# A change to a kernel

A Trainium2 kernel in raw Bass. Each change is traced through the code before it is run; then its result is given, and at the end why.

## The inputs

From the reference program:

~~~python
kernel_name = 'mk_seq_postln_d1_jaxref_r8_9094c1'
~~~

The reference program's inputs, by name, type and shape:

~~~text
L0_attn_x: float32 [2, 512, 512]
L0_attn_in_proj_w: float32 [18560, 512]
L0_attn_conv_w: float32 [10240, 1, 4]
L0_attn_conv_b: float32 [10240]
L0_attn_dt_bias: float32 [128]
L0_attn_A_log: float32 [128]
L0_attn_D: float32 [128]
L0_attn_norm_w: float32 [8192]
L0_attn_out_proj_w: float32 [512, 8192]
L0_ffn_lora_A: float32 [8, 16, 512]
L0_ffn_lora_B: float32 [8, 512, 16]
L0_ffn_W: float32 [512, 512]
L0_ffn_bias: float32 [512]
L0_ffn_lora_weights: float32 [8]
~~~

## The kernel

This version passes the check below. Parts that the changes do not touch are left out, as marked.

~~~python
import concourse.bass as bass
from concourse import mybir
from contextlib import ExitStack
F32 = mybir.dt.float32
F32R = mybir.dt.float32r
ALU = mybir.AluOpType
ACT = mybir.ActivationFunctionType
AX = mybir.AxisListType
P = 128
BATCH, SEQ, HID = 2, 512, 512
TOK = BATCH * SEQ
KC = HID // P
HEADS, HD, NST, GROUPS, TAPS = 128, 64, 128, 8, 4
INTER = HEADS * HD
CHUNKS = TOK // P
CPB = CHUNKS // BATCH
UNITS = 2 * GROUPS
UH = HEADS // UNITS
UT = UH * HD // P
GW = INTER // GROUPS
EPS = 1e-5
BLK = 32
BY_DVE = frozenset([(0, 3), (0, 5)])
BY_POOL = frozenset([(0, 4)])
TURNED = sorted(BY_DVE | BY_POOL)
HALVES = (slice(0, HID // 2), slice(HID // 2, HID))
TILE_GATE, TILE_HS, TILE_B, TILE_C, TILE_DT = 0, INTER // P, 2 * INTER // P, 2 * INTER // P + GROUPS, 2 * INTER // P + 2 * GROUPS
WORK = [
    [[("G1", 0, (1,)), ("G1", 1, (1,))], [("G1", 2, (1,)), ("G1", 3, (1,))], [("H", 0, (0, 1))], [("H", 1, (0, 1))],
     [("H", 2, (0, 1))], [("H", 3, (0, 1))], [("G0", 0, (0,)), ("G0", 1, (0,))], [("G0", 2, (0,)), ("G0", 3, (0,))]],
    [[("G1", 0, (1,)), ("G1", 1, (1,))], [("G1", 2, (1,)), ("G1", 3, (1,)), ("B", 0, (0, 1))],
     [("C", 0, (0, 1))], [("H", 0, (0, 1))], [("H", 1, (0, 1))], [("H", 2, (0, 1)), ("G0", 0, (0,))],
     [("H", 3, (0, 1)), ("G0", 1, (0,))], [("G0", 2, (0,)), ("G0", 3, (0,))]],
]
FIRST = [("DT", 0, (0, 1)), ("B", 0, (0, 1)), ("G0", 0, (0,)), ("C", 0, (0, 1)), ("G0", 1, (0,)), ("H", 0, (0, 1)),
         ("H", 1, (0, 1)), ("H", 2, (0, 1)), ("H", 3, (0, 1)), ("G0", 2, (0,)), ("G0", 3, (0,))]
class Tile:
    def __init__(self, kind, j, batches, n, item, e):
        self.kind, self.j, self.batches, self.n, self.item, self.e = kind, j, batches, n, item, e
def _tiles(work, e):
    out, n, item = [], 0, 0
    for step_e, chunk, (kind, j, batches) in work:
        out.append((step_e, chunk, Tile(kind, j, batches, n, item, step_e)))
        n, item = n + 1, item + len(batches)
    return out, n, item
_pro, PRE_TILES, PRE_ITEMS = _tiles([(1, 7, w) for w in FIRST], 1)
PROLOGUE = [t for _, _, t in _pro]
_all, GRP_TILES, GRP_ITEMS = _tiles([(e, c, w) for e in range(2) for c in range(8) for w in WORK[e][c]], 0)
STEP_TILES = [[[t for te, tc, t in _all if (te, tc) == (e, c)] for c in range(8)] for e in range(2)]
LOOP_TILES = [t for _, _, t in _all]
BANKS = 3
assert PRE_ITEMS % BANKS == 0 and GRP_ITEMS % BANKS == 0 and GRP_TILES % 2 == 0
WO_LOADS = {STEP_TILES[0][4][0].n: (0, 1, (0, 1, 2, 3)), STEP_TILES[1][4][0].n: (1, 0, (0, 1)), 2: (0, 0, (2, 3))}
def wait(eng, sem, value):
    if not (isinstance(value, int) and value <= 0):
        eng.wait_ge(sem, value)
def bcast(ap, at, n):
    dims = [list(d) for d in ap.ap]
    return bass.AP(tensor=ap.tensor, offset=ap.offset, ap=dims[:at] + [[0, n]] + dims[at:])
def mixer_ffn_kernel(nc, x_t, x_tok, w_t, unit_chan, group_chan, dt_bias, a_log, wo_t,
                     ffn_w, lora_a, lora_b, lora_w, ffn_bias, eye, upper, out):
    ctx = ExitStack()
    with ctx:
        def sb(name, shape, dt=F32):
            return ctx.enter_context(nc.sbuf_tensor(name, shape, dt))
        def sem(name):
            return ctx.enter_context(nc.semaphore(name))
        def pair(name):
            return [sem(f"{name}{i}") for i in range(2)]
        acum_d = nc.dram_tensor("acum_d", (CHUNKS, HEADS, P), F32, kind="Internal").ap()
        eacum_d = nc.dram_tensor("eacum_d", (CHUNKS, 2, HEADS // 2, P), F32, kind="Internal").ap()
        elast_d = nc.dram_tensor("elast_d", (HEADS, CHUNKS), F32, kind="Internal").ap()
        turned_d = nc.dram_tensor("turned_d", (2, UT, BLK, UT * P), F32, kind="Internal").ap()
        tok_d = nc.dram_tensor("tok_d", (P, UNITS, 3 * CHUNKS * UH), F32, kind="Internal").ap()
# ... lines 75 to 78 left out
        c_new = sb("c_new", [P, TOK])
# ... lines 80 to 122 left out
        proj = [ctx.enter_context(nc.psum_tensor(f"proj{i}", [P, SEQ], F32)) for i in range(BANKS)]
        p_hid = ctx.enter_context(nc.psum_tensor("p_hid", [P, UH, HD], F32))
        p_yd = ctx.enter_context(nc.psum_tensor("p_yd", [P, UT, P], F32))
        p_st = ctx.enter_context(nc.psum_tensor("p_st", [P, 512], F32))
        p_out = ctx.enter_context(nc.psum_tensor("p_out", [P, HID], F32))
        p_misc = ctx.enter_context(nc.psum_tensor("p_misc", [P, 512], F32))
# ... lines 129 to 133 left out
        w_hi_ready, w_lo_ready = sem("w_hi_ready"), sem("w_lo_ready")
        wo_hi_ready, wo_lo_ready = sem("wo_hi_ready"), sem("wo_lo_ready")
        proj_ready = sem("proj_ready")
        proj_free = [sem(f"proj_free{i}") for i in range(BANKS)]
        tap3_done, tap2_done, tap1_done = sem("tap3_done"), sem("tap2_done"), sem("tap1_done")
        hs_ready, b_ready, c_ready = sem("hs_ready"), sem("b_ready"), sem("c_ready")
        hid_ready, xdt_ready, xd_ready = sem("hid_ready"), sem("xdt_ready"), sem("xd_ready")
        blocks_turned, blocks_stored, x_here, dt_blk_ready = sem("blocks_turned"), sem("blocks_stored"), sem("x_here"), sem("dt_blk_ready")
# ... lines 142 to 172 left out
        G = GROUPS - 1
        FFN_BANK = lambda t: proj[1 + t % 2][:]
        LAST_BANKS = (FFN_BANK(CHUNKS - 1), p_hid[:].rearrange("p a b -> p (a b)"))
        block = ctx.enter_context(nc.Block())
        def step(g, e, c):
            return g * 16 + (8 * e + c)
        def carried(g, e, c):
            return g * 12 + (6 * e + 3 * (c // CPB) + c % CPB)
        def updates(g, e, c):
            return g * 12 + (6 * e + 3 * (c // CPB) + min(c % CPB + 1, 3))
        def bslot(c):
            return c - c // CPB
        def decays(g, e, c):
            return g * 8 + (4 * e + 2 * (c // CPB) + min(c % CPB, 2))
        def after(e, c):
            return (0, e, c + 1) if c < 7 else ((0, 1, 0) if e == 0 else (1, 0, 0))
        def ahead(e, c, n):
            k = 8 * e + c + n
            return k // 16, k % 16 // 8, k % 8
        def dslot(c):
            return 0 if c % 2 else 1 + c // 2 % 2
        def decay_round(g, e, c):
            return 8 * g + (4 * e + c // 2 + 1) if c % 2 else 4 * g + (2 * e + c // 4 + 1)
        def turn_n(g, e, c):
            return g * len(TURNED) + (TURNED.index((e, c)) + 1)
        def hid_n(g, e, c):
            return g * (16 - len(TURNED)) + sum(1 for k in range(8 * e + c + 1) if (k // 8, k % 8) not in TURNED)
        def turn_at(g, e, c, last):
            o, te, tc = ahead(e, c, 2)
            return (g + o, te, tc) if (te, tc) in TURNED and not (last and o) else None
        def tile_n(g, t):
            return t.n if g is None else g * GRP_TILES + (PRE_TILES + t.n)
        def item_n(g, t, i):
            return t.item + i if g is None else g * GRP_ITEMS + (PRE_ITEMS + t.item + i)
        def bank(t, i):
            return (t.item + i) % BANKS
        def bank_use(g, t, i):
            k = (t.item + i) // BANKS + 1
            return k if g is None else g * (GRP_ITEMS // BANKS) + (PRE_ITEMS // BANKS + k)
        def conv_n(g, t, i):
            if g is None:
                return sum(2 for s in PROLOGUE if s.kind in "BCH" and s.n < t.n) + i + 1
            before = sum(2 for s in LOOP_TILES if s.kind in "BCH" and s.n < t.n)
            return g * (2 * (2 * UT + 2)) + (2 * (UT + 2) + before + i + 1)
        def unit_of(g, t):
            if g is None:
                return 0
            return 2 * g + (t.e if t.kind == "G1" else t.e + 1)
        def uslot_of(t):
            return t.e if t.kind == "G1" else 1 - t.e
        def wslot(g, t):
            return (t.n if g is None else PRE_TILES + t.n) % 2
        def tiles_of(e, c, last):
            return [t for t in STEP_TILES[e][c] if not (last and e == 1 and t.kind != "G1")]
        def split_after(e, c, i, last):
            n = STEP_TILES[e][c][i].n + 2
            off, t = divmod(n, GRP_TILES)
            t = LOOP_TILES[t]
            if last and (off or (t.e == 1 and t.kind != "G1")):
                return None
            return off, t
        def groups(body):
            for g in range(GROUPS):
                body(g, g == GROUPS - 1)
        def raw_round(g, t):
            return t.n // 2 + 1 if g is None else g * (GRP_TILES // 2) + ((PRE_TILES + t.n) // 2 + 1)
        def wo_src(j):
            return wo_raw[:, j, :] if j < 2 else c_new[:, (j - 2) * HID:(j - 1) * HID]
        def chan_count(g, t):
            if g is None:
                return 16
            return 48 * g + (32 if t.e == 0 else 80)
        def free_w(eng, g, t):
            seq = PROLOGUE if g is None else LOOP_TILES
            k = t.n - 2
            if k >= 0:
                eng.wait_ge(proj_ready, item_n(g, seq[k], len(seq[k].batches) - 1) + 1)
            elif g is not None:
                if g == 0:
                    p = PROLOGUE[k]
                    eng.wait_ge(proj_ready, item_n(None, p, len(p.batches) - 1) + 1)
                else:
                    p = LOOP_TILES[k]
                    eng.wait_ge(proj_ready, item_n(g - 1, p, len(p.batches) - 1) + 1)
        def load_unit(q, u, slot):
            q.dma_start(tok[:, slot].rearrange("p a b c -> p (a b c)"),
                         tok_d[:, bass.ds(u, 1), :].rearrange("p o n -> p (o n)")).then_inc(unit_loaded[slot], 16)
            load_elast(q, u, slot)
        def load_elast(q, u, slot):
            src = elast_d[bass.ds(u * UH, UH), :].rearrange("a b -> (a b)")
            q.dma_start(elast[:, slot].rearrange("p a b -> p (a b)"),
                         bass.AP(tensor=src.tensor, offset=src.offset, ap=[[0, P], [1, UH * CHUNKS]])).then_inc(unit_loaded[slot], 16)
        def load_channels(q, u, slot):
            q.dma_start(uch[:, slot, :], unit_chan[bass.ds(u, 1)].rearrange("o p n -> p (o n)")).then_inc(unit_loaded[slot], 16)
        def load_group(q, g):
            q.dma_start(gch[:].rearrange("p a b -> p (a b)"),
                         group_chan[bass.ds(g, 1)].rearrange("o p n -> p (o n)")).then_inc(group_loaded, 16)
        def load_decay(q, g, e, c):
            wait(q, yd_ready, step(g, e, c) - (1 if c % 2 else 3))
            src = acum_d[c, (2 * g + e) * UH:(2 * g + e + 1) * UH, :]
            q.dma_start(decay[:, dslot(c)].rearrange("p a b -> p (a b)"),
                        bass.AP(tensor=src.tensor, offset=src.offset, ap=[[0, P], [1, UH * P]])).then_inc(decay_loaded[dslot(c)], 16)
        def load_eac(q, g, e, c):
            wait(q, dh_ready, 0 if step(g, e, c) == 1 else step(g, e, c))
            for h2 in range(2):
                src = eacum_d[c, h2, (2 * g + e) * UT:(2 * g + e + 1) * UT, :]
                q.dma_start(eac[h2 * HD:(h2 + 1) * HD].rearrange("p a b -> p (a b)"),
                             bass.AP(tensor=src.tensor, offset=src.offset,
                                     ap=[[0, HD], [1, UT * P]])).then_inc(eac_loaded, 16)
        @block.sync
        def _(sp):
            def store_blocks(g, e, c):
                n = turn_n(g, e, c)
                sp.wait_ge(blocks_turned, n)
                wait(sp, x_here, 64 * (n - 2))
                sp.dma_start(turned_d[n % 2].rearrange("i a n -> (i a) n"),
                             x_blk[:].rearrange("p q j b -> p (q j b)")).then_inc(blocks_stored, 16)
            def load_blocks(g, e, c):
                n = turn_n(g, e, c)
                sp.wait_ge(blocks_stored, 16 * n)
                wait(sp, x_here, 64 * (n - 1))
                wait(sp, xdt_ready, step(g, e, c) - 1)
                for q in range(UT):
                    sp.dma_start(x_tok_sb[q * BLK:(q + 1) * BLK, n % 2].rearrange("a i j b -> a i (j b)"),
                                 turned_d[n % 2, :, :, q * P:(q + 1) * P].rearrange("i a n -> a i n")).then_inc(x_here, 16)
            def load_w(g, t):
                n = tile_n(g, t) - 1
                if g is None and t.n < 2:
                    n = 0
                wait(sp, w_hi_ready, n)
                wait(sp, w_lo_ready, n)
                sp.dma_start(raw[:, wslot(g, t), :], w_src(g, t)).then_inc(raw_loaded[wslot(g, t)], 16)
            def load_wo(g, e, j):
                n = (2 * g + (e - 1)) * UT + (j + 1)
                wait(sp, wo_hi_ready, n)
                wait(sp, wo_lo_ready, n)
                sp.dma_start(wo_src(j), wo_t[bass.ds((2 * g + e) * UT + j, 1)].rearrange("o p n -> p (o n)")
                             ).then_inc(wo_loaded[j], 16)
            def w_src(g, t):
                if t.kind == "DT":
                    at = TILE_DT
                elif t.kind in "BC":
                    at = {"B": TILE_B, "C": TILE_C}[t.kind] + (0 if g is None else g + 1)
                else:
                    at = (TILE_HS if t.kind == "H" else TILE_GATE) + unit_of(g, t) * UT + t.j
                return w_t[bass.ds(at, 1)].rearrange("o p n -> p (o n)")
            load_w(None, PROLOGUE[0])
            for b in range(BATCH):
                for k in range(KC):
                    sp.dma_start(x_raw[:, k, b * SEQ:(b + 1) * SEQ], x_t[:, k, b * SEQ:(b + 1) * SEQ]).then_inc(x_loaded[b][k], 16)
                if b == 0:
                    load_w(None, PROLOGUE[1])
            for t in PROLOGUE[2:9]:
                load_w(None, t)
            sp.wait_ge(scanned, 2)
            sp.dma_start(acum_d.rearrange("c h l -> h c l"), sc[2].rearrange("h (c l) -> h c l", c=CHUNKS)).then_inc(acum_stored, 16)
# ... lines 329 to 334 left out
            load_decay(sp, 0, 0, 0)
            load_w(None, PROLOGUE[9])
            load_decay(sp, 0, 0, 1)
            load_w(None, PROLOGUE[10])
            sp.wait_ge(eacum_stored, 48)
            load_eac(sp, 0, 0, 1)
            for slot in range(2):
                sp.wait_ge(unit_loaded[slot], 16)
                load_elast(sp, slot, slot)
            load_w(0, LOOP_TILES[0])
            sp.wait_ge(c_ready, 2)
            for j in range(UT):
                load_wo(0, 0, j)
            sp.wait_ge(tok_laid, 4)
            sp.wait_ge(dt_laid, 1)
            sp.dma_start(tok_d.rearrange("p u n -> p (u n)"),
                         tok_all.rearrange("p u q c h -> p (u q c h)")).then_inc(toks_stored, 16)
            load_w(0, LOOP_TILES[1])
            load_decay(sp, 0, 0, 2)
            def load_tile(g, t, last):
                if last and t.e == 1 and t.kind != "G1":
                    return
                load_w(g, t)
                if t.n in WO_LOADS:
                    off, we, js = WO_LOADS[t.n]
                    if not (last and off) and (g + off, we) != (0, 0):
                        for j in js:
                            load_wo(g + off, we, j)
            load_tile(0, LOOP_TILES[2], False)
            load_tile(0, LOOP_TILES[3], False)
            sp.wait_ge(toks_stored, 16)
            sp.wait_ge(tok_here, 1)
            def body(g, last):
                for e in range(2):
                    for c in range(8):
                        o1, e1, c1 = ahead(e, c, 1)
                        if c1 % CPB and not (last and o1) and (g, e, c) != (0, 0, 0):
                            load_eac(sp, g + o1, e1, c1)
                        od, ed, cd = ahead(e, c, 2 if c % 2 else 4)
                        if not (last and od):
                            load_decay(sp, g + od, ed, cd)
                        turned = turn_at(g, e, c, last)
                        if turned:
                            store_blocks(*turned)
                        tiles = tiles_of(e, c, last)
                        for i, t in enumerate(tiles):
                            off, n = divmod(t.n + 4, GRP_TILES)
                            if not (last and off):
                                load_tile(g + off, LOOP_TILES[n], last)
                            if i == 0 and turned:
                                load_blocks(*turned)
                        if not tiles and turned:
                            load_blocks(*turned)
                        if g == 0 and e == 0:
                            sp.dma_start(acc[:, c, :], x_tok[:, c, :]).then_inc(acc_loaded, 16)
                        if c == 7 and not last:
                            load_channels(sp, 2 * g + (e + 2), e)
                            load_unit(sp, 2 * g + (e + 2), e)
                        if e == 0 and c == 4 and not last:
                            load_group(sp, g + 1)
                        if last and (e, c) == (0, 7):
                            for dst, src in ((ffn_w_sb, ffn_w), (lora_a_sb, lora_a), (lora_b_sb, lora_b),
                                             (bias_sb, bass.AP(tensor=ffn_bias.tensor, offset=0, ap=[[0, P], [1, HID]])),
                                             (lw[:], lora_w)):
                                sp.dma_start(dst, src).then_inc(ffn_loaded, 16)
            groups(body)
            for t in range(CHUNKS):
                if t < CHUNKS - 1:
                    sp.wait_ge(normed, t + 1)
                else:
                    sp.wait_ge(last_normed, 1)
                sp.dma_start(out[t], acc[:, t, :]).then_inc(stored, 16)
            sp.wait_ge(stored, 16 * CHUNKS)
        @block.tensor
        def _(pe):
            def project(g, t):
                n = tile_n(g, t)
                ws = wslot(g, t)
                pe.wait_ge(w_hi_ready, n + 1)
                pe.wait_ge(w_lo_ready, n + 1)
                for i, b in enumerate(t.batches):
                    dst = proj[bank(t, i)]
                    wait(pe, proj_free[bank(t, i)], bank_use(g, t, i) - 1)
                    cols = slice(b * SEQ, (b + 1) * SEQ)
                    for k in range(KC):
                        if t.kind == "DT":
                            pe.wait_ge(x_lo_ready, KC * i + k + 1)
                        nc.tensor.matmul(dst[:], w_hi[:, ws, k, :], x_hi[:, k, cols], start=(k == 0), stop=False)
                        nc.tensor.matmul(dst[:], w_hi[:, ws, k, :], x_lo[:, k, cols], start=False, stop=False)
                        mm = nc.tensor.matmul(dst[:], w_lo[:, ws, k, :], x_hi[:, k, cols], start=False, stop=(k == KC - 1))
                    mm.then_inc(proj_ready, 1)
            def front(g, e, c):
                u = 2 * g + e
                if (e, c) not in TURNED:
                    wait(pe, xdt_ready, step(g, e, c))
                    if c == 0 or c == CPB:
                        pe.wait_ge(hs_ready, 8 * u + (8 if c else 7 if u else 4))
                    for j in range(UT):
# ... lines 433 to 435 left out
                if e == 0:
                    if c % CPB == 0:
                        pe.wait_ge(b_ready, 2 * g + 2)
                        pe.wait_ge(c_ready, 2 * g + 2)
                    wait(pe, cb_taken, 8 * g + c)
                    wait(pe, var_taken, 8 * g - 2 + min(c, 2))
# ... lines 442 to 468 left out
            def carried_out(g, e, c):
                pe.wait_ge(state_ready, updates(g, e, c - 1))
                for j in range(UT):
                    mm = nc.tensor.matmul(p_st[:, j * P:(j + 1) * P],
                                          state[:, 2 * j:2 * j + 2, :].rearrange("p a b -> p (a b)"),
                                          cT[:, c * P:(c + 1) * P], start=True, stop=True)
                mm.then_inc(yoff_ready, 1)
            def norm_sum(g, c, last):
                pe.wait_ge(sqs_ready, step(g, 1, c) + 1)
                pe.wait_ge(cb_taken, 8 * g + (8 if c < 6 or last else c + 3))
                wait(pe, var_taken, 8 * g + c)
                if last:
                    nc.tensor.matmul(p_misc[:, 2 * P:2 * P + 1], sqs[:, c, :], ones[:], start=True, stop=False)
                mm = nc.tensor.matmul(p_misc[:, 2 * P:2 * P + 1], last_sqs(c) if last else sqs[:, c, :], ones[:], start=not last, stop=True)
                mm.then_inc(var_ready, 1)
            def to_tokens(n, src):
                banks = [p_hid[:].rearrange("p a b -> p (a b)"), p_yd[:].rearrange("p a b -> p (a b)")]
                for h in range(2):
                    if n == 2:
                        pe.wait_ge(dt_turned, h + 1)
                    else:
                        wait(pe, tok_laid, n + h - 3)
                    for i in range(4):
                        mm = nc.tensor.transpose(banks[h][:, i * P:(i + 1) * P], src[:, (4 * h + i) * P:(4 * h + i + 1) * P], ident[:])
                    mm.then_inc(pe_pre, 1)
# ... lines 494 to 498 left out
                        if tile.kind == "G1" and tile.e == 1:
# ... lines 500 to 503 left out
            def turn(t):
                pe.wait_ge(centred, t + 1)
                wait(pe, yt_copied, t)
                for k in range(KC):
                    mm = nc.tensor.transpose(proj[0][:, k * P:(k + 1) * P], acc[:, t, k * P:(k + 1) * P], ident[:])
                mm.then_inc(ln_turned, 1)
            def ffn(t, between=None):
                pe.wait_ge(w_folded, KC)
                wait(pe, ffn_sum, t - 1)
                pe.wait_ge(yt_copied, t + 1)
                for k in range(KC):
                    if k == 2 and between is not None:
                        turn(between)
                    mm = nc.tensor.matmul(FFN_BANK(t), yT(t)[:, k, :], ffn_w_sb[:, k, :], start=(k == 0), stop=(k == KC - 1))
                mm.then_inc(ffn_out, 1)
            def last_ffn():
                t = CHUNKS - 1
                wait(pe, ffn_sum, t - 1)
                pe.wait_ge(yt_copied, t + 1)
                for bank_of, cols in zip(LAST_BANKS, HALVES):
                    for k in range(KC):
                        mm = nc.tensor.matmul(bank_of[:, cols], yT(t)[:, k, :], ffn_w_sb[:, k, cols], start=(k == 0), stop=(k == KC - 1))
                    mm.then_inc(ffn_out, 1)
            def running_sums():
                for h, psum in enumerate((p_st, p_out)):
                    pe.wait_ge(dt_turned, h + 1)
                    for i in range(4):
                        c = 4 * h + i
                        mm = nc.tensor.matmul(psum[:, i * P:(i + 1) * P], sc[1][:, c * P:(c + 1) * P], tri[:], start=True, stop=True)
                    mm.then_inc(summed, 1)
# ... lines 534 to 624 left out
        def _(act):
            def split_hi(g, t):
                s = wslot(g, t)
                act.wait_ge(raw_loaded[s], 16 * raw_round(g, t))
                free_w(act, g, t)
                nc.scalar.activation(w_hi[:, s].rearrange("p a b -> p (a b)"), raw[:, s, :], ACT.Copy).then_inc(w_hi_ready, 1)
            def drain_proj(g, t, items=(0, 1)):
                for i, b in enumerate(t.batches):
                    if i not in items:
                        continue
                    act.wait_ge(proj_ready, item_n(g, t, i) + 1)
                    src = proj[bank(t, i)][:]
                    u, us = unit_of(g, t), uslot_of(t)
                    cols = slice(b * SEQ, (b + 1) * SEQ)
                    if t.kind in ("G0", "G1"):
                        wait(act, gated, 8 * u if t.kind == "G1" else 8 * u - 4)
                        nc.scalar.activation(gate[:, b, t.j, :], src, ACT.Silu).then_inc(proj_free[bank(t, i)], 1)
                        continue
                    if t.kind == "H":
                        wait(act, gated, 8 * u - 8)
                        dst, w, bias = hs[:, us, t.j, cols], conv_w(us, t.j, 3), conv_w(us, t.j, 4)
                        act.wait_ge(unit_loaded[us], chan_count(g, t))
                    else:
                        k = "BC".index(t.kind)
                        if t.kind == "C":
                            wait(act, c_ready, 0 if g is None else 2 * g + 2)
                            wait(act, wo_lo_ready, 0 if g is None else (2 * g + 2) * UT)
                        dst, w, bias = (bT, c_new)[k][:, cols], gch[:, k, 3:4], gch[:, k, 4:5]
                        act.wait_ge(group_loaded, 16 if g is None else 16 * g + 32)
                    nc.scalar.activation(dst, src, ACT.Identity, scale=w, bias=bias).then_inc(tap3_done, 1)
            def silus(g, tiles, items=(0, 1)):
                for t in tiles:
                    for i, b in enumerate(t.batches):
# ... lines 658 to 666 left out
                        else:
                            nc.scalar.activation(cT[:, cols], c_new[:, cols], ACT.Silu).then_inc(c_ready, 1)
            def lookahead(g, e, c, i, last):
                nxt = split_after(e, c, i, last)
                if nxt:
                    split_hi(g + nxt[0], nxt[1])
            def wo_split_hi(g, e, js):
                for j in js:
                    act.wait_ge(wo_loaded[j], 32 * g + 16 * (e + 1))
                    wait(act, out_ready, step(g, e, 0))
                    nc.scalar.activation(wo_hi[:, j, :], wo_src(j), ACT.Identity,
                                         scale=norm_w(e, j)).then_inc(wo_hi_ready, 1)
            def centre(t):
                act.wait_ge(mean_ready, t + 1)
                nc.scalar.activation(acc[:, t, :], acc[:, t, :], ACT.Identity, bias=minus_mean[:, 0, t:t + 1]).then_inc(centred, 1)
            def normalize(t):
                act.wait_ge(shift_ready, t + 1)
                nc.scalar.activation(acc[:, t, :], acc[:, t, :], ACT.Identity, scale=rstd[:, 1, t:t + 1],
                                     bias=shift[:, t:t + 1]).then_inc(normed, 1)
            def copy_turned(t):
                act.wait_ge(ln_turned, t + 1)
                wait(act, ffn_out, t - 1)
                nc.scalar.activation(yT(t), proj[0][:].rearrange("p (k l) -> p k l", k=KC),
                                     ACT.Copy).then_inc(yt_copied, 1)
            def last_skip(c):
                act.wait_ge(hs_ready, 16 * G + 16)
                for j in range(UT):
                    ins = nc.scalar.activation(dh[:, j, :], hs[:, 1, j, c * P:(c + 1) * P], ACT.Identity, scale=d_skip(1)[:, j:j + 1])
                ins.then_inc(dskip_done if c % CPB else dh_ready, 1)
            def gaps(g, e, c):
                act.wait_ge(decay_loaded[dslot(c)], 16 * decay_round(g, e, c))
                if c == 0 and not (2 * g + e == 0):
                    act.wait_ge(unit_loaded[e], 48 * g + 32)
                for h in range(UH):
                    ins = nc.scalar.activation(decay[:, dslot(c), h, :], decay[:, dslot(c), h, :], ACT.Relu, scale=-1.0,
                                               bias=tok[:, e, 0, c, h:h + 1])
                ins.then_inc(gap_ready, 1)
            def high_gated(s):
                wait(act, out_ready, s)
                nc.scalar.activation(g_hi[:].rearrange("p a b -> p (a b)"), y[:].rearrange("p a b -> p (a b)"),
                                     ACT.Copy).then_inc(ghi_ready, 1)
            def save_half(g, c):
                act.wait_ge(out_ready, step(g, 0, c) + 1)
                wait(act, out_added, 8 * g - 7 + c)
                nc.scalar.activation(half[:, c, :], p_out[:], ACT.Copy).then_inc(half_saved, 1)
            def exps(c):
                nc.scalar.activation(decay[:, dslot(c)], decay[:, dslot(c)], ACT.Exp, scale=-1.0).then_inc(exp_ready, 1)
            def lay_tokens(n, q):
                banks = [p_hid[:].rearrange("p a b -> p (a b)"), p_yd[:].rearrange("p a b -> p (a b)")]
                for h in range(2):
                    act.wait_ge(pe_pre, 2 * n + h + 1)
                    nc.scalar.activation(tok_all[:, :, q, 4 * h:4 * h + 4, :].rearrange("p u c h -> p c u h"),
                                         banks[h].rearrange("p (c u h) -> p c u h", c=4, u=UNITS),
                                         ACT.Copy).then_inc(tok_laid, 1)
# ... lines 721 to 774 left out
            drain_proj(None, PROLOGUE[8], (0,))
            silus(None, PROLOGUE[5:9], (0,))
            drain_proj(None, PROLOGUE[8], (1,))
            drain_proj(None, PROLOGUE[9])
            act.wait_ge(gap_ready, 1)
            exps(0)
            gaps(0, 0, 1)
            act.wait_ge(gap_ready, 2)
            exps(1)
            act.wait_ge(w_lo_ready, PRE_TILES + 1)
            split_hi(0, LOOP_TILES[1])
            drain_proj(None, PROLOGUE[10])
            def body(g, last):
                for e in range(2):
                    for c in range(8):
                        s = step(g, e, c)
                        off, ne, ncn = after(e, c)
                        tiles = tiles_of(e, c, last)
                        if e == 1 and c == 7 and not last:
                            act.wait_ge(yoff_ready, carried(g, 1, 7))
                            silus(g, [t for t in LOOP_TILES if t.kind == "C"])
                        if tiles:
                            drain_proj(g, tiles[0])
# ... lines 798 to 812 left out
                        else:
# ... lines 814 to 816 left out
                            if not (last and o2):
                                exps(c2)
                        late = c == 1 or (last and e == 1)
                        if (g, e, c) == (0, 0, 0):
                            lookahead(g, e, c, 1, last)
# ... lines 822 to 839 left out
                        silus(g, [t for t in tiles if t.kind == "H"])
                        if (e, c) == (1, 2) and not last:
                            silus(g, [t for t in LOOP_TILES if t.kind == "B"])
                        if last and e == 1 and c >= 3:
                            copy_turned(c - 3)
# ... lines 845 to 863 left out
            normalize(4)
            centre(7)
            copy_turned(7)
            normalize(5)
            normalize(6)
        @block.gpsimd
        def _(pool):
            def split_lo(g, t):
                s = wslot(g, t)
                pool.wait_ge(w_hi_ready, tile_n(g, t) + 1)
                nc.gpsimd.tensor_tensor(w_lo[:, s].rearrange("p a b -> p (a b)"), raw[:, s, :],
                                        w_hi[:, s].rearrange("p a b -> p (a b)").bitcast(F32), ALU.subtract).then_inc(w_lo_ready, 1)
            def split_both(g, t):
                s = wslot(g, t)
                pool.wait_ge(raw_loaded[s], 16 * raw_round(g, t))
                free_w(pool, g, t)
                nc.gpsimd.tensor_copy(w_hi[:, s].rearrange("p a b -> p (a b)"), raw[:, s, :]).then_inc(w_hi_ready, 1)
                split_lo(g, t)
            def lay_dt(u):
                g, e = u // 2, u % 2
                if g:
                    pool.wait_ge(unit_loaded[e], 48 * g + 32)
                wait(pool, xdt_ready, 8 * u)
                for r in range(2):
                    nc.gpsimd.tensor_copy(dt_blk[:, :, r::2, :], tok[:, e, 1].rearrange("p c (j q) -> p c q j", j=UT)).then_inc(dt_blk_ready, 1)
            def scale_tokens(g, e, c):
                pool.wait_ge(x_here, 64 * turn_n(g, e, c))
                pool.wait_ge(yd_ready, step(g, e, c))
                pool.wait_ge(dt_blk_ready, 2 * (2 * g + e + 1))
                nc.gpsimd.tensor_tensor(xdt[:].rearrange("p h d -> p (h d)").rearrange("p (j i b) -> p i j b", j=UT, i=UT),
                                        x_tok_sb[:, turn_n(g, e, c) % 2], bcast(dt_blk[:, c], 3, BLK), ALU.mult).then_inc(xdt_ready, 1)
            def decay_hidden(g, e, c):
                if c % CPB == CPB - 1:
                    return
                pool.wait_ge(xdt_ready, step(g, e, c) + 1)
                wait(pool, st_ready, updates(g, e, c) - 1)
                n = updates(g, e, c)
                nc.gpsimd.tensor_tensor(xd[:], xdt[:], bcast(tok[:, e, 2, c, :], 2, HD), ALU.mult).then_inc(xd_scaled, 1)
                pool.wait_ge(xd_scaled, n)
                nc.gpsimd.tensor_copy(xd_hi[:], xd[:]).then_inc(xdhi_ready, 1)
                pool.wait_ge(xdhi_ready, n)
                nc.gpsimd.tensor_tensor(xd_lo[:], xd[:], xd_hi[:].bitcast(F32), ALU.subtract).then_inc(xd_ready, 1)
            def skip(g, e, c):
                if c == 0 or c == CPB:
                    u = 2 * g + e
                    pool.wait_ge(hs_ready, 8 * u + (8 if c else 7 if u else 4))
                nc.gpsimd.tensor_tensor(dh[:], hs[:, e, :, c * P:(c + 1) * P], bcast(d_skip(e), 2, P), ALU.mult
                                        ).then_inc(dskip_done if c % CPB else dh_ready, 1)
            nc.gpsimd.memset(ones[:], 1.0)
            nc.gpsimd.memset(minus_half[:], -0.5).then_inc(pool_pre, 1)
            pool.wait_ge(pool_pre, 1)
            for t in PROLOGUE[:6]:
                split_both(None, t)
            pool.wait_ge(dt_turned, 2)
            nc.gpsimd.tensor_copy(tok_all[:, :, 1, :, :].rearrange("p u c h -> p c u h"),
                                  sc[1].rearrange("p (c u h) -> p c u h", c=CHUNKS, u=UNITS)).then_inc(dt_laid, 1)
            for t in PROLOGUE[6:]:
                split_both(None, t)
            split_both(0, LOOP_TILES[0])
            skip(0, 0, 0)
            pool.wait_ge(tok_here, 1)
            lay_dt(0)
            decay_hidden(0, 0, 0)
            split_lo(0, LOOP_TILES[1])
            pool.wait_ge(unit_loaded[0], 32)
            def body(g, last):
                for e in range(2):
                    for c in range(8):
                        s = step(g, e, c)
                        off, ne, ncn = after(e, c)
                        if c % CPB:
                            pool.wait_ge(dskip_done, carried(g, e, c))
                            pool.wait_ge(yoff_scaled, carried(g, e, c))
                            nc.gpsimd.tensor_tensor(dh[:], dh[:], eac[:], ALU.add).then_inc(dh_ready, 1)
                        if c % CPB in (1, 2):
                            pool.wait_ge(yoff_ready, carried(g, e, c))
                            pool.wait_ge(state_ready, updates(g, e, c) - 1)
                            nc.gpsimd.tensor_tensor(state[:], state[:], bcast(elast[:, e, :, c], 2, HD), ALU.mult).then_inc(state_decayed, 1)
                        if last and e == 1 and c >= 3:
                            rstd_of(0, c - 3)
                        tiles = tiles_of(e, c, last)
                        for i, t in enumerate(tiles):
                            nxt = split_after(e, c, i, last)
                            if nxt:
                                split_lo(g + nxt[0], nxt[1])
                            if i == 0 and (g, e, c) == (0, 0, 0):
                                decay_hidden(0, 0, 1)
                            elif (g, e, c) == (0, 0, 0):
                                gate_y(0, 0, 0)
                                skip(0, 0, 1)
                            elif i == 0:
                                if (ne, ncn) in BY_POOL:
                                    scale_tokens(g + off, ne, ncn)
                                gate_y(g, e, c)
                                lagged_rms(g, e, c)
                                if not (last and off):
                                    if not (last and e == 1 and c > 0):
                                        skip(g + off, ne, ncn)
                                    decay_hidden(g + off, ne, ncn)
                        if not tiles:
                            if (ne, ncn) in BY_POOL:
                                scale_tokens(g + off, ne, ncn)
                            if c == 7:
                                lagged_rms(g, e, c)
                            gate_y(g, e, c)
                            if c < 7:
                                lagged_rms(g, e, c)
                            if not (last and off):
                                decay_hidden(g + off, ne, ncn)
                                if not (last and e == 1 and c > 0):
                                    skip(g + off, ne, ncn)
                        if c == 7 and not (last and off):
                            lay_dt(2 * g + e + 1)
                        if last and e == 1 and c >= 5:
                            rstd_of(1, c - 5)
                            shift_of(c - 5)
            def gate_y(g, e, c):
                pool.wait_ge(y_ready, step(g, e, c) + 1)
                if c == CPB:
                    for t in [t for t in LOOP_TILES if t.kind == "G1" and t.e == e]:
                        pool.wait_ge(proj_free[bank(t, 0)], bank_use(g, t, 0))
                elif c == 0:
                    tiles = [t for t in LOOP_TILES if t.kind == "G0" and t.e == 1 - e]
                    gg = g if e else g - 1
                    if g == 0 and e == 0:
                        gg, tiles = None, [t for t in PROLOGUE if t.kind == "G0"]
                    for t in tiles:
                        pool.wait_ge(proj_free[bank(t, 0)], bank_use(gg, t, 0))
                nc.gpsimd.tensor_tensor(y[:], y[:], gate[:, c // CPB, :, (c % CPB) * P:(c % CPB + 1) * P],
                                        ALU.mult).then_inc(gated, 1)
            def inv_rms(g, c):
                pool.wait_ge(var_taken, 8 * g + c + 1)
                nc.gpsimd.tensor_tensor(rs[:, c:c + 1], var[:, c:c + 1], minus_half[:], ALU.pow).then_inc(rs_ready, 1)
            def lagged_rms(g, e, c):
                if e == 1 and c > 1:
                    inv_rms(g, c - 2)
                elif e == 0 and c < 2 and not (g == 0):
                    inv_rms(g - 1, 6 + c)
            def rstd_of(w, t):
                pool.wait_ge(ln_stats[w], t + 1)
                nc.gpsimd.tensor_tensor(rstd[:, w, t:t + 1], var_eps[:, w, t:t + 1], minus_half[:], ALU.pow).then_inc(ln_rstd[w], 1)
            def shift_of(t):
                pool.wait_ge(ln_rstd[1], t + 1)
                nc.gpsimd.tensor_tensor(shift[:, t:t + 1], minus_mean[:, 1, t:t + 1], rstd[:, 1, t:t + 1], ALU.mult).then_inc(shift_ready, 1)
            groups(body)
# ... lines 1009 to 1036 left out
            def conv(g, t):
                for i in range(len(t.batches)):
                    for shift in (1, 2, 3):
                        tap(g, t, i, shift)
# ... lines 1041 to 1062 left out
            def turn_blocks(g, e, c):
                u = 2 * g + e
                wait(dve, blocks_stored, 16 * (turn_n(g, e, c) - 1))
                dve.wait_ge(hs_ready, 8 * u + (8 if c >= CPB else 7 if u else 4))
                nc.vector.transpose(x_blk[:], hs[:, e, :, c * P:(c + 1) * P].rearrange("p j (q a) -> p q j a", q=UT)
                                    ).then_inc(blocks_turned, 1)
            def mix(g, e, c):
                dve.wait_ge(exp_ready, step(g, e, c) + 1)
                dve.wait_ge(cb_taken, 8 * g + (c + 1 if e == 0 else 8))
                nc.vector.tensor_tensor(decay[:, dslot(c)], decay[:, dslot(c)], bcast(cb[:, c, :], 1, UH), ALU.mult).then_inc(mix_ready, 1)
            def add_out(g, c):
                dve.wait_ge(out_ready, step(g, 1, c) + 1)
                dve.wait_ge(half_saved, 8 * g + c + 1)
                nc.vector.tensor_tensor(half[:, c, :], half[:, c, :], p_out[:], ALU.add).then_inc(out_summed, 1)
            def take_var(g, c):
                dve.wait_ge(var_ready, 8 * g + c + 1)
                wait(dve, rs_ready, 8 * g + c)
                nc.vector.tensor_scalar(var[:, c:c + 1], p_misc[:, 2 * P:2 * P + 1], 1.0 / GW, EPS, ALU.mult, ALU.add).then_inc(var_taken, 1)
            def wo_split_lo(g, e, js):
                for j in js:
                    dve.wait_ge(wo_hi_ready, (2 * g + e) * UT + (j + 1))
                    nc.vector.scalar_tensor_tensor(out=wo_lo[:, j, :], in0=wo_src(j), scalar=norm_w(e, j),
                                                   in1=wo_hi[:, j, :].bitcast(F32), op0=ALU.mult, op1=ALU.subtract).then_inc(wo_lo_ready, 1)
            def low_gated(s):
                dve.wait_ge(ghi_ready, s + 1)
                nc.vector.tensor_tensor(g_lo[:].rearrange("p a b -> p (a b)"), y[:].rearrange("p a b -> p (a b)"),
                                        g_hi[:].rearrange("p a b -> p (a b)").bitcast(F32), ALU.subtract).then_inc(glo_ready, 1)
            def scale_off(g, e, c):
                dve.wait_ge(yoff_ready, carried(g, e, c))
                dve.wait_ge(eac_loaded, 32 * carried(g, e, c))
                nc.vector.tensor_tensor(eac[:], p_st[:].rearrange("p (a b) -> p a b", a=UT), eac[:],
                                        ALU.mult).then_inc(yoff_scaled, 1)
            def add_normed(g, c):
                dve.wait_ge(rs_ready, 8 * g + c + 1)
                dve.wait_ge(out_summed, 8 * g + c + 1)
                wait(dve, out_added, 8 * g + c)
                nc.vector.scalar_tensor_tensor(out=acc[:, c, :], in0=half[:, c, :], scalar=rs[:, c:c + 1], in1=acc[:, c, :],
                                               op0=ALU.mult, op1=ALU.add).then_inc(out_added, 1)
            def ln_stats_1(w, t):
                if w == 0:
                    dve.wait_ge(out_added, 8 * G + t + 1)
                else:
                    dve.wait_ge(ffn_sum, t + 1)
                nc.vector.bn_stats(stats[:, w, :], acc[:, t, :]).then_inc(bn_done[w], 1)
            def ln_stats_2(w, t):
                dve.wait_ge(bn_done[w], 2 * t + 1)
                nc.vector.bn_aggr(mv[:, w, :], stats[:, w, :]).then_inc(bn_done[w], 1)
            def ln_stats_3(w, t):
                dve.wait_ge(bn_done[w], 2 * t + 2)
                mean = nc.vector.tensor_scalar(minus_mean[:, w, t:t + 1], mv[:, w, 0:1], -1.0, None, ALU.mult)
                if w == 0:
                    mean.then_inc(mean_ready, 1)
                nc.vector.tensor_scalar(var_eps[:, w, t:t + 1], mv[:, w, 1:2], EPS, None, ALU.add).then_inc(ln_stats[w], 1)
            def ln_begin(w, t):
                ln_stats_1(w, t)
                ln_stats_2(w, t)
                ln_stats_3(w, t)
            def add_ffn(t):
                dve.wait_ge(ffn_out, t + 1)
                dve.wait_ge(ln_rstd[0], t + 1)
                nc.vector.scalar_tensor_tensor(out=acc[:, t, :], in0=FFN_BANK(t), scalar=rstd[:, 0, t:t + 1], in1=bias_sb,
                                               op0=ALU.mult, op1=ALU.add).then_inc(ffn_sum, 1)
            def fold_weight(k):
                dve.wait_ge(lora_ready, k + 1)
                nc.vector.tensor_tensor(ffn_w_sb[:, k, :], ffn_w_sb[:, k, :], FFN_BANK(k), ALU.add).then_inc(w_folded, 1)
            count = [0]
            def chain(ins):
                count[0] += 1
                ins.then_inc(dve_pre, 1)
                dve.wait_ge(dve_pre, count[0])
            pre_taps = iter([(t, i, shift) for t in PROLOGUE if t.kind in "BCH" for i in range(BATCH) for shift in (1, 2, 3)])
            def taps(n):
                for _ in range(n):
                    tap(None, *next(pre_taps))
# ... lines 1137 to 1307 left out
def kernel(L0_attn_x, L0_attn_in_proj_w, L0_attn_conv_w, L0_attn_conv_b, L0_attn_dt_bias, L0_attn_A_log, L0_attn_D,
# ... lines 1309 to 1312 left out
    def lay(a):
        return np.ascontiguousarray(np.asarray(a))
# ... lines 1315 to 1340 left out
    ins = [nc.dram_tensor(k, a.shape, mybir.dt.from_np(a.dtype), kind="ExternalInput").ap() for k, a in arrays.items()]
    out = nc.dram_tensor("out", (CHUNKS, P, HID), F32, kind="ExternalOutput").ap()
# ... lines 1343 to 1346 left out
~~~

## The check

Each version is built for the chip and then run in the instruction-level simulator with its race detector on. The run must end, and the outputs must be finite and agree with the reference within bounds. A version can fail by a data race, a semaphore race, a deadlock, NaN or inf, wrong values, a read of memory that it has not written, or a refusal by the build. The simulator fills memory that was never written with NaN and refuses most reads of bytes that still belong to an earlier tile.

## Change 1, to the kernel above

~~~diff
--- before.py
+++ after.py
@@ -20,36 +20,39 @@
 GW = INTER // GROUPS
 EPS = 1e-5
 BLK = 32
-BY_DVE = frozenset([(0, 3), (0, 5)])
-BY_POOL = frozenset([(0, 4)])
+BY_DVE = frozenset([(0, 2), (0, 3), (0, 5), (1, 1)])
+BY_POOL = frozenset([(0, 4), (0, 6)])
 TURNED = sorted(BY_DVE | BY_POOL)
 HALVES = (slice(0, HID // 2), slice(HID // 2, HID))
 TILE_GATE, TILE_HS, TILE_B, TILE_C, TILE_DT = 0, INTER // P, 2 * INTER // P, 2 * INTER // P + GROUPS, 2 * INTER // P + 2 * GROUPS
 WORK = [
-    [[("G1", 0, (1,)), ("G1", 1, (1,))], [("G1", 2, (1,)), ("G1", 3, (1,))], [("H", 0, (0, 1))], [("H", 1, (0, 1))],
+    [[("G1", 2, (1,)), ("G1", 3, (1,))], [("G1", 0, (1,)), ("G1", 1, (1,))], [("H", 0, (0, 1))], [("H", 1, (0, 1))],
      [("H", 2, (0, 1))], [("H", 3, (0, 1))], [("G0", 0, (0,)), ("G0", 1, (0,))], [("G0", 2, (0,)), ("G0", 3, (0,))]],
-    [[("G1", 0, (1,)), ("G1", 1, (1,))], [("G1", 2, (1,)), ("G1", 3, (1,)), ("B", 0, (0, 1))],
+    [[("G1", 2, (1,)), ("G1", 3, (1,))], [("G1", 0, (1,)), ("G1", 1, (1,)), ("B", 0, (0, 1))],
      [("C", 0, (0, 1))], [("H", 0, (0, 1))], [("H", 1, (0, 1))], [("H", 2, (0, 1)), ("G0", 0, (0,))],
      [("H", 3, (0, 1)), ("G0", 1, (0,))], [("G0", 2, (0,)), ("G0", 3, (0,))]],
 ]
 FIRST = [("DT", 0, (0, 1)), ("B", 0, (0, 1)), ("G0", 0, (0,)), ("C", 0, (0, 1)), ("G0", 1, (0,)), ("H", 0, (0, 1)),
          ("H", 1, (0, 1)), ("H", 2, (0, 1)), ("H", 3, (0, 1)), ("G0", 2, (0,)), ("G0", 3, (0,))]
+KEPT = (2, 3)
 class Tile:
-    def __init__(self, kind, j, batches, n, item, e):
+    def __init__(self, kind, j, batches, n, item, e, w, kept):
         self.kind, self.j, self.batches, self.n, self.item, self.e = kind, j, batches, n, item, e
+        self.w, self.kept = w, kept
 def _tiles(work, e):
-    out, n, item = [], 0, 0
+    out, n, item, w = [], 0, 0, 0
     for step_e, chunk, (kind, j, batches) in work:
-        out.append((step_e, chunk, Tile(kind, j, batches, n, item, step_e)))
-        n, item = n + 1, item + len(batches)
-    return out, n, item
-_pro, PRE_TILES, PRE_ITEMS = _tiles([(1, 7, w) for w in FIRST], 1)
+        kept = kind == "G1" and j in KEPT
+        out.append((step_e, chunk, Tile(kind, j, batches, n, item, step_e, w - len(KEPT) + KEPT.index(j) if kept else w, kept)))
+        n, item, w = n + 1, item + len(batches), w + (not kept)
+    return out, n, item, w
+_pro, PRE_TILES, PRE_ITEMS, PRE_W = _tiles([(1, 7, w) for w in FIRST], 1)
 PROLOGUE = [t for _, _, t in _pro]
-_all, GRP_TILES, GRP_ITEMS = _tiles([(e, c, w) for e in range(2) for c in range(8) for w in WORK[e][c]], 0)
+_all, GRP_TILES, GRP_ITEMS, GRP_W = _tiles([(e, c, w) for e in range(2) for c in range(8) for w in WORK[e][c]], 0)
 STEP_TILES = [[[t for te, tc, t in _all if (te, tc) == (e, c)] for c in range(8)] for e in range(2)]
 LOOP_TILES = [t for _, _, t in _all]
 BANKS = 3
-assert PRE_ITEMS % BANKS == 0 and GRP_ITEMS % BANKS == 0 and GRP_TILES % 2 == 0
+assert PRE_ITEMS % BANKS == 0 and GRP_ITEMS % BANKS == 0 and GRP_W % 2 == 0
 WO_LOADS = {STEP_TILES[0][4][0].n: (0, 1, (0, 1, 2, 3)), STEP_TILES[1][4][0].n: (1, 0, (0, 1)), 2: (0, 0, (2, 3))}
 def wait(eng, sem, value):
     if not (isinstance(value, int) and value <= 0):
@@ -200,8 +203,8 @@
         def turn_at(g, e, c, last):
             o, te, tc = ahead(e, c, 2)
             return (g + o, te, tc) if (te, tc) in TURNED and not (last and o) else None
-        def tile_n(g, t):
-            return t.n if g is None else g * GRP_TILES + (PRE_TILES + t.n)
+        def weight_n(g, t):
+            return t.w if g is None else g * GRP_W + (PRE_W + t.w)
         def item_n(g, t, i):
             return t.item + i if g is None else g * GRP_ITEMS + (PRE_ITEMS + t.item + i)
         def bank(t, i):
@@ -221,21 +224,21 @@
         def uslot_of(t):
             return t.e if t.kind == "G1" else 1 - t.e
         def wslot(g, t):
-            return (t.n if g is None else PRE_TILES + t.n) % 2
+            return (t.w if g is None else PRE_W + t.w) % 2
         def tiles_of(e, c, last):
             return [t for t in STEP_TILES[e][c] if not (last and e == 1 and t.kind != "G1")]
         def split_after(e, c, i, last):
             n = STEP_TILES[e][c][i].n + 2
             off, t = divmod(n, GRP_TILES)
             t = LOOP_TILES[t]
-            if last and (off or (t.e == 1 and t.kind != "G1")):
+            if t.kept or (last and (off or (t.e == 1 and t.kind != "G1"))):
                 return None
             return off, t
         def groups(body):
             for g in range(GROUPS):
                 body(g, g == GROUPS - 1)
         def raw_round(g, t):
-            return t.n // 2 + 1 if g is None else g * (GRP_TILES // 2) + ((PRE_TILES + t.n) // 2 + 1)
+            return t.w // 2 + 1 if g is None else g * (GRP_W // 2) + ((PRE_W + t.w) // 2 + 1)
         def wo_src(j):
             return wo_raw[:, j, :] if j < 2 else c_new[:, (j - 2) * HID:(j - 1) * HID]
         def chan_count(g, t):
@@ -296,7 +299,7 @@
                     sp.dma_start(x_tok_sb[q * BLK:(q + 1) * BLK, n % 2].rearrange("a i j b -> a i (j b)"),
                                  turned_d[n % 2, :, :, q * P:(q + 1) * P].rearrange("i a n -> a i n")).then_inc(x_here, 16)
             def load_w(g, t):
-                n = tile_n(g, t) - 1
+                n = weight_n(g, t) - 1
                 if g is None and t.n < 2:
                     n = 0
                 wait(sp, w_hi_ready, n)
@@ -341,7 +344,6 @@
             for slot in range(2):
                 sp.wait_ge(unit_loaded[slot], 16)
                 load_elast(sp, slot, slot)
-            load_w(0, LOOP_TILES[0])
             sp.wait_ge(c_ready, 2)
             for j in range(UT):
                 load_wo(0, 0, j)
@@ -349,12 +351,12 @@
             sp.wait_ge(dt_laid, 1)
             sp.dma_start(tok_d.rearrange("p u n -> p (u n)"),
                          tok_all.rearrange("p u q c h -> p (u q c h)")).then_inc(toks_stored, 16)
-            load_w(0, LOOP_TILES[1])
             load_decay(sp, 0, 0, 2)
             def load_tile(g, t, last):
                 if last and t.e == 1 and t.kind != "G1":
                     return
-                load_w(g, t)
+                if not t.kept:
+                    load_w(g, t)
                 if t.n in WO_LOADS:
                     off, we, js = WO_LOADS[t.n]
                     if not (last and off) and (g + off, we) != (0, 0):
@@ -408,7 +410,7 @@
         @block.tensor
         def _(pe):
             def project(g, t):
-                n = tile_n(g, t)
+                n = weight_n(g, t)
                 ws = wslot(g, t)
                 pe.wait_ge(w_hi_ready, n + 1)
                 pe.wait_ge(w_lo_ready, n + 1)
@@ -781,8 +783,6 @@
             gaps(0, 0, 1)
             act.wait_ge(gap_ready, 2)
             exps(1)
-            act.wait_ge(w_lo_ready, PRE_TILES + 1)
-            split_hi(0, LOOP_TILES[1])
             drain_proj(None, PROLOGUE[10])
             def body(g, last):
                 for e in range(2):
@@ -870,7 +870,7 @@
         def _(pool):
             def split_lo(g, t):
                 s = wslot(g, t)
-                pool.wait_ge(w_hi_ready, tile_n(g, t) + 1)
+                pool.wait_ge(w_hi_ready, weight_n(g, t) + 1)
                 nc.gpsimd.tensor_tensor(w_lo[:, s].rearrange("p a b -> p (a b)"), raw[:, s, :],
                                         w_hi[:, s].rearrange("p a b -> p (a b)").bitcast(F32), ALU.subtract).then_inc(w_lo_ready, 1)
             def split_both(g, t):
@@ -919,12 +919,10 @@
                                   sc[1].rearrange("p (c u h) -> p c u h", c=CHUNKS, u=UNITS)).then_inc(dt_laid, 1)
             for t in PROLOGUE[6:]:
                 split_both(None, t)
-            split_both(0, LOOP_TILES[0])
             skip(0, 0, 0)
             pool.wait_ge(tok_here, 1)
             lay_dt(0)
             decay_hidden(0, 0, 0)
-            split_lo(0, LOOP_TILES[1])
             pool.wait_ge(unit_loaded[0], 32)
             def body(g, last):
                 for e in range(2):
~~~

### Trace

1. The hunks, in order.
- Header: `BY_DVE` gains (0,2) and (1,1), and `BY_POOL` gains (0,6). `TURNED` grows from 3 to 6 entries, which touches `x_blk`, `turned_d`, `x_tok_sb`, `xdt` and their semaphores.
- `WORK`: the G1 tiles with j=2,3 now come before j=0,1 in both halves.
- `Tile`/`_tiles`: new fields `w` and `kept`, new totals `PRE_W` and `GRP_W`, and a changed assert.
- `tile_n` becomes `weight_n`; `wslot` and `raw_round` use `w`; `split_after` returns None for kept tiles. Touched: `raw`, `w_hi`, `w_lo`, `raw_loaded`, `w_hi_ready`, `w_lo_ready`.
- SP: `load_w` counts weights, the two prologue loads of LOOP_TILES[0] and [1] go, and `load_tile` skips `load_w` for kept tiles.
- PE: `project` waits by weight number.
- ACT: one wait and `split_hi(0, LOOP_TILES[1])` go.
- Pool: `split_both(0, LOOP_TILES[0])` and `split_lo(0, LOOP_TILES[1])` go.

2. Numbering. FIRST has 11 tiles, none kept, so PRE_W = 11 and PRE_ITEMS = 18. The e=0 half has 12 tiles with 2 kept, the e=1 half 14 with 2 kept. So GRP_TILES = 26, GRP_W = 22 and GRP_ITEMS = 36, and the asserts hold. In e=0: n=0,1 are kept with w=-2,-1; n=2,3 (G1 0,1) have w=0,1; H tiles n=4..7 have w=2..5; G0 tiles n=8..11 have w=6..9. In e=1: n=12,13 are kept with w=8,9; n=14,15,16 have w=10,11,12; C is n=17; n=24,25 (G0 2,3) have w=20,21.

3. Do kept tiles name the right weights? For g=0, n=0: weight 11-2=9, prologue G0 j=2 of unit 0, and `unit_of` gives G1 e=0 unit 0. For n=12: w=8 is G0 j=2 of unit 2g+1, the same unit. For g=1, n=0: 22+11-2=31, which is g=0's w=20 with unit 2·0+2=2, the unit wanted. The bytes match.

4. Is a slot overwritten while a kept tile still needs it? `free_w` still uses `k = t.n - 2`. For n=2 (w=0) the old weight is w=-2, last read by n=0, and k=0. For n=14 (w=10) the old weight is w=8, last read by n=12, and k=12. For n=4 (w=2), k=2 holds w=0. `eng.wait_ge(proj_ready, item_n(g, seq[k], ...) + 1)` therefore still names the last reader.

5. Raw rounds. Weight N=11+22g+w goes to slot N%2 in round N//2+1. `g * (GRP_W // 2) + ((PRE_W + t.w) // 2 + 1)` equals that, and `wslot` has the same parity. Each non-kept tile is loaded once (n=2,3 explicitly, then n+4 from tile n) and split once (n+2 from tile n). In the last group n=10,11 lead to None and n=12,13 split 14,15, the final loads.

6. Removed `act.wait_ge(w_lo_ready, PRE_TILES + 1)`: can ACT's increment of `w_hi_ready` mix with Pool's? The first ACT split is now n=2, behind `free_w` on the projection of n=0. PE reaches that after projecting PROLOGUE[10], which waited `w_hi_ready` and `w_lo_ready` at 11. All Pool increments precede; this closes.

7. First loads: `load_w(0, LOOP_TILES[2])` has N=11 and waits for 10; N=12 waits for 11. Pool's prologue gives 11, with free_w needing only prologue projections. In body n=0, N=13 waits for 12, the split of n=2 after the projection of n=0. No cycle appears.

8. Turned blocks. For g=0 the numbers are (0,2)=1, (0,3)=2, (0,4)=3, (0,5)=4, (0,6)=5, (1,1)=6. Before load n overwrites `x_tok_sb[..., n % 2]`, SP waits `xdt_ready` ≥ step-1; the reader of n-2 is at step-2 or earlier, so it is done. `turned_d[n % 2]` is guarded by `x_here` 64·(n-2), where the load of n-2 counts. `x_blk` is guarded by `blocks_stored`. For (1,1) the wait is `hs_ready` 8u+7 with u=2g+1, met by the H silus of e=0. `lay_dt` rewrites `dt_blk` only after `xdt_ready` 8u, so the (1,1) read is past. Parts of `body` and `front` are left out, so the DVE side of `xdt` is not judged.

9. Gate order: `gate_y` at c==CPB waits for every G1 tile's bank use, so the swap of j order is harmless.

10. `load_tile` does a second thing: `WO_LOADS` key 2 gives `load_wo(g, 0, 2)` and `(g, 0, 3)`, whose destination is `c_new[:, (j - 2) * HID:(j - 1) * HID]`. That buffer also holds the C tile of the next group. What kept these DMAs behind the last reader of `c_new`?
The C tile (n=17) is drained into `c_new` at (1,2). Its reader is the ACT at (1,7): `act.wait_ge(yoff_ready, carried(g, 1, 7))`, then `silus(g, [... "C"])`, which reads `c_new[:, cols]` and increments `c_ready`. `load_wo` contains no wait on `c_ready`; only the prologue has `sp.wait_ge(c_ready, 2)`.

11. Before the change, SP at (1,7), tile n=24, called `load_w(g+1, LOOP_TILES[2])`, which waited `w_hi_ready` for all tiles up to LOOP_TILES[0] of g+1. ACT makes that split in the lookahead of n=24, in step (1,7), after the C silus at the top of that step. This carried the order.

12. After the change, g=0: N for (1, n=2) is 11+22=33, so the wait is 32: weights 0..31. Weight 31 is w=20, tile n=24, split by the lookahead of n=22 in step (1,6), before the C silus. LOOP_TILES[0] of group 1 is kept and never split. The order through `w_hi_ready` is gone. `w_lo_ready` 32 comes from Pool at n=22 likewise.

13. Do other SP waits replace it? `load_wo(1, 0, 2)` waits `wo_hi_ready` and `wo_lo_ready` at 4+3=7. The C drain at (1,2) already waited `wo_lo_ready` 8, so both are long met. At (1,7) `load_decay(g+1, 0, 1)` waits `yd_ready` 16, the PE product of step 15. That needs `exp_ready` 16 through `mix`, and the prologue does exps(0) and exps(1) ahead, so the exps of step 15 precede ACT's step (1,7). The last `load_eac`, at (1,6), waits `dh_ready` 15. `turn_at(g,1,7)` is (0,1), not turned. No printed wait names an event after the silus. Some of PE's order in `body` and `front` is left out, but the printed waits of SP show no edge from ACT's C silu.

14. So the DMA into `c_new` from `wo_t` (j=2 columns 0..511, j=3 columns 512..1023) and ACT's Silu read of the same bytes are unordered. This occurs at the end of each of groups 0..6, and if the DMA lands first, `cT` gets projection weights. The Trainium skill's DMA page says that the ordering available to a DMA is a semaphore wait before issue; none is present here.

15. Weighing: weight reuse, slots, rounds and turned blocks check out. The lost side effect of the split of LOOP_TILES[0] exposes `c_new` at (0,1,7). Wrong values could follow, but the detector would report the unordered pair first. The forecast is a data race on `c_new` between SP's `load_wo` DMA and ACT's C silu.

Verdict before the run: it fails with a data race (chance of passing: 10 in 100).

### Result

The version failed with a data race.

~~~text
RaceCondition: Single-core race (core 0)
WRITE(c_new) without proper synchronization with prior op READ(c_new) which is Activation instruction #340, but this WRITE is only synchronized with Activation instructions through #332. The current op is SDMA packets on HWDGE queue of SP (qSPDynamicHW) engines 0,1,2,3,4,5,6,7,8,9,10,11,12,13,14,15 (#144 on engine 0).
Prior Instruction I-12149 : ACT Activation wait:S[proj_free1]>=14 out=[dt.float32@cT_set:[[1024, 128], [1, 512]]] in=[dt.float32@c_new_set:[[1024, 128], [1, 512]], 0, 1, 0] func=ActivationFunctionType.Silu  update:S[c_ready]++1
Current Instruction I-339 :  SP DMACopy wait:S[wo_lo_ready]>=7 out=[dt.float32@c_new_set:[[1024, 128], [1, 512]]] in=[dt.float32@wo_t_set+655360:[[512, 128], [1, 512]]] queue=qSPDynamicHW mode=Copy oob_is_err=True cce_op=AluOpType.bypass single_packet=False ant_dge_precooked=True  update:S[wo_loaded2]+=16
~~~

## Trying a fix

Steps 10 to 14 found this fault. The write into `c_new` updating `wo_loaded2`, with `wo_lo_ready` at 7, is `load_wo(1, 0, 2)`; Activation #340 is the C silu, beyond #332. `load_wo` needs a `c_ready` wait, which covers j=3 too.

~~~diff
--- before.py
+++ after.py
@@ -308,4 +308,6 @@
             def load_wo(g, e, j):
                 n = (2 * g + (e - 1)) * UT + (j + 1)
+                if j >= 2:
+                    sp.wait_ge(c_ready, 2 * g + 2)
                 wait(sp, wo_hi_ready, n)
                 wait(sp, wo_lo_ready, n)
~~~

The C silus at the end of group g-1 bring `c_ready` to 2g+2, so both DMAs into `c_new` now follow the reads. The old split wait came later in ACT's order, so a new deadlock is unlikely. Later increments come from ACT after the counted ones. The remaining risk is a second fault in the added turned blocks of groups 1 to 7, whose DVE code is left out. Chance of passing: 83 in 100.

The patched version passed the check.

The patch cures the fault: the run confirms that the `c_ready` wait puts both DMAs into `c_new` behind the C silus (simulator only; the patched version was not run on a chip). Kept tiles and added turned blocks stay. SP's later loads can queue behind the new wait. At e=1 the count is already met, and at g=0 it repeats the prologue's wait. Of DVE's code for the turned blocks, `turn_blocks` is printed after all; the lines that call it are left out.

## Why change 1 failed

The rule comes from message and code: a DMA that overwrites bytes which an engine other than its issuer reads needs a wait, before it is issued, on an event that implies that the last read is done. Before the change `load_w` waited `w_hi_ready` at 38, which included a split that ACT issued after those reads; at 32 it does not. A chip could be harmed too, since the skill's DMA page has engine waits done by the issuing sequencer, and none here covers the read; the harm itself is not run.

The trace in hindsight. The forecast was right, with the message's buffer, DMA and reader. Steps 10 to 12 decided it: the `c_new` reuse, the lost edge through the split of `LOOP_TILES[0]`, and the recount of the wait as 32. Step 13's value 7 matches the printed `S[wo_lo_ready]>=7`.

Step 13 rested partly on left-out lines of `body` and `front`; the result settles that they supply no edge. Step 8 left the DVE side of `xdt` unjudged and relied on partly left-out silus; the patched version keeps the new turned chunks and passes, which closes that doubt for the simulator only.

To carry over. When a change removes a wait, lowers its value or alters what it counts, on any queue, find which later write, by a DMA or an engine, relied on that wait to stay behind another buffer's last reader, here `c_new`.
